# Hand-over from attention to the expert tiles, with rescheduled weight splitting, table building and scatters

A Trainium2 kernel in raw Bass, reviewed for correctness before it was run.

## The reference

~~~python
import numpy as np
import jax
import jax.numpy as jnp
def _softmax(x, axis=-1):
    return jax.nn.softmax(x, axis=axis)
def _gelu(x):
    return jax.nn.gelu(x, approximate=True)
def _silu(x):
    return jax.nn.silu(x)
def _sigmoid(x):
    return jax.nn.sigmoid(x)
def _layernorm(x, axis=-1, eps=1e-05):
    m = jnp.mean(x, axis=axis, keepdims=True)
    v = jnp.var(x, axis=axis, keepdims=True)
    return (x - m) / jnp.sqrt(v + eps)
def _scatter_add(tgt, idx, src, axis=0):
    return tgt.at[idx].add(src)
def _segment_sum(src, seg, n):
    return jax.ops.segment_sum(src, seg, n)
kernel_name = 'mk_seq_preln_d1_jaxref_r8_7d34bc'
def setup_inputs(seed: int=0):
    np.random.seed(seed)
    _w = jnp.asarray
    def _L0_attn_setup():
        import jax, jax.numpy as jnp
        import numpy as np
        key = jax.random.key(seed)
        k1, k2, k3 = jax.random.split(key, 3)
        N, S, D = (8, 256, 128)
        x = jax.random.normal(k1, (N, S, D), dtype=jnp.float32)
        std = np.sqrt(2.0 / D).astype(np.float32)
        w_lhs = jax.random.normal(k2, (1, 1, D), dtype=jnp.float32) * std
        w_rhs = jax.random.normal(k3, (1, 1, D), dtype=jnp.float32) * std
        return {'x': x, 'w_lhs': w_lhs, 'w_rhs': w_rhs}
    _L0_attn_in = _L0_attn_setup()
    def _L0_ffn_setup():
        import math
        import jax, jax.numpy as jnp
        import numpy as np
        TOP_K = 2
        _GELU_C = math.sqrt(2.0 / math.pi)
        def gelu_new(x):
            return 0.5 * x * (1.0 + jnp.tanh(_GELU_C * (x + 0.044715 * x * x * x)))
        key = jax.random.key(seed)
        ks = jax.random.split(key, 6)
        B, T, C, E, H = (2, 256, 128, 8, 512)
        s_in = 1.0 / math.sqrt(C)
        s_hid = 1.0 / math.sqrt(H)
        return {'x': jax.random.normal(ks[0], (B, T, C), dtype=jnp.float32), 'router_w': jax.random.normal(ks[1], (E, C), dtype=jnp.float32) * s_in, 'w_fc': jax.random.normal(ks[2], (E, C, H), dtype=jnp.float32) * s_in, 'b_fc': jax.random.normal(ks[3], (E, H), dtype=jnp.float32) * 0.02, 'w_proj': jax.random.normal(ks[4], (E, H, C), dtype=jnp.float32) * s_hid, 'b_proj': jax.random.normal(ks[5], (E, C), dtype=jnp.float32) * 0.02}
    _L0_ffn_in = _L0_ffn_setup()
    _d = {'L0_attn_x': _L0_attn_in['x'], 'L0_attn_w_lhs': _L0_attn_in['w_lhs'], 'L0_attn_w_rhs': _L0_attn_in['w_rhs'], 'L0_ffn_router_w': _L0_ffn_in['router_w'], 'L0_ffn_w_fc': _L0_ffn_in['w_fc'], 'L0_ffn_b_fc': _L0_ffn_in['b_fc'], 'L0_ffn_w_proj': _L0_ffn_in['w_proj'], 'L0_ffn_b_proj': _L0_ffn_in['b_proj']}
    _x0 = _d['L0_attn_x']
    _d['L0_attn_x'] = jax.random.normal(jax.random.fold_in(jax.random.key(seed), 1), (4, 1024, 128), dtype=_x0.dtype)
    del _x0
    return _d
def reference(L0_attn_x, L0_attn_w_lhs, L0_attn_w_rhs, L0_ffn_router_w, L0_ffn_w_fc, L0_ffn_b_fc, L0_ffn_w_proj, L0_ffn_b_proj):
    def _L0_attn_ref(x, w_lhs, w_rhs):
        import jax, jax.numpy as jnp
        import numpy as np
        lhs = x * w_lhs
        rhs = x * w_rhs
        scores = jnp.einsum('nsd,ntd->nst', lhs, rhs)
        attn = jax.nn.softmax(scores, axis=2)
        return jnp.einsum('nst,ntd->nsd', attn, x)
    def _L0_ffn_ref(x, router_w, w_fc, b_fc, w_proj, b_proj):
        import math
        import jax, jax.numpy as jnp
        import numpy as np
        TOP_K = 2
        _GELU_C = math.sqrt(2.0 / math.pi)
        def gelu_new(x):
            return 0.5 * x * (1.0 + jnp.tanh(_GELU_C * (x + 0.044715 * x * x * x)))
        B, T, C = x.shape
        E = router_w.shape[0]
        N = B * T
        xf = x.reshape(N, C)
        logits = xf @ router_w.T
        probs = jax.nn.softmax(logits, axis=-1)
        topk_probs, topk_idx = jax.lax.top_k(probs, TOP_K)
        topk_probs = topk_probs / jnp.sum(topk_probs, axis=-1, keepdims=True)
        combine = jnp.zeros((N, E), dtype=x.dtype).at[jnp.arange(N)[:, None], topk_idx].add(topk_probs)
        h = gelu_new(jnp.einsum('nc,ech->neh', xf, w_fc) + b_fc)
        out = jnp.einsum('neh,ehc->nec', h, w_proj) + b_proj
        y = jnp.einsum('nec,ne->nc', out, combine)
        return y.reshape(B, T, C)
    x = L0_attn_x
    x = x + _L0_attn_ref(_layernorm(x, axis=-1), L0_attn_w_lhs, L0_attn_w_rhs)
    x = x + _L0_ffn_ref(_layernorm(x, axis=-1), L0_ffn_router_w, L0_ffn_w_fc, L0_ffn_b_fc, L0_ffn_w_proj, L0_ffn_b_proj)
    return x
_drawn_inputs = setup_inputs
def setup_inputs(seed=0):
    import zlib
    import numpy as np
    out = dict(_drawn_inputs(seed))
    spreads = {}
    factors = {'L0_ffn_b_fc': 6.116, 'L0_ffn_b_proj': 4.093}
    for name, (base, spread) in spreads.items():
        noise = np.random.default_rng([zlib.crc32(name.encode()), seed]).standard_normal(out[name].shape)
        drawn = base * np.exp(spread * noise) if base else spread * noise
        out[name] = jnp.asarray(drawn.astype(out[name].dtype))
    for name, factor in factors.items():
        out[name] = (out[name] * factor).astype(out[name].dtype)
    return out
~~~

## The kernel before

This version passed the check below.

Parts that the change does not touch are left out, as marked.

~~~python
import math
from contextlib import ExitStack
import concourse.bass as bass
from concourse import mybir
P = 128
F32 = mybir.dt.float32
F32R = mybir.dt.float32r
F16 = mybir.dt.float16
U32 = mybir.dt.uint32
I32 = mybir.dt.int32
ALU = mybir.AluOpType
ACT = mybir.ActivationFunctionType
AX_X = mybir.AxisListType.X
RMAX = bass.bass_isa.ReduceOp.max
EPS = 1e-5
TOP = 2.0 ** 14
TO_WHOLE = 1.5 * 2.0 ** 23
def preln_attention_moe(nc, x, w_lhs, w_rhs, router_wT, w_fc, b_fc, w_proj, b_proj, out):
    NT = x.shape[1]
    D = x.shape[2]
    E = router_wT.shape[1]
    HID = w_fc.shape[2]
    HC = HID // P
    B = 4
    BT = NT // B
    S = BT * P
    N = NT * P
    K = 2
    ROW = D + 4
    NUMBER, FIRST_EXPERT, GATES = D, D + 1, D + 2
    H = 2
    W = H * P
    NB = 8
    FULL = 3 * NB
    NTILES = FULL + (K * N + E * (P - 1)) // P - H * FULL
    TURNS = -(-NTILES // NB)
    NTABLE = TURNS * NB
    for n in (2, 3, 4):
        assert (K * n * S - E * (W - 1)) // W >= (n - 1) * NB
    GROUPS = [slice(0, NB), slice(NB, 2 * NB), slice(2 * NB, FULL), slice(FULL, NTABLE)]
    ORDER = list(range(FULL - 4))
# ... lines 42 to 47 left out
    NH = 4
    NR = 2 * NB
    slots = nc.dram_tensor("slots", [E * N, ROW], F32, kind="Internal").ap()
    SPARE = K * N + E * W
    results = nc.dram_tensor("results", [SPARE + NTABLE * W, D], F32, kind="Internal").ap()
    assert D == P and NT % (B * 8) == 0 and E == 8
    with ExitStack() as ctx:
        def sb(name, shape, dt):
            return ctx.enter_context(nc.sbuf_tensor(name, shape, dt))
        def sem(name):
            return ctx.enter_context(nc.semaphore(name))
        TU = BT // 2
        UNITS = 2 * B
        HALF = TU * P
        AUG = D + 1 + E
        RING = 12
        assert HALF == 512 and TU == 4
        ROUNDS = [(b * BT + half * TU, b * BT + half * TU + TU) if b == B - 2 else (b * BT, (b + 1) * BT)
                  for b in range(B) for half in range(2 if b == B - 2 else 1)]
        ROUNDS_BY = [sum(stop <= (b + 1) * BT for _, stop in ROUNDS) for b in range(B)]
# ... lines 68 to 179 left out
        bank = [ctx.enter_context(nc.psum_tensor(f"bank{i}", [P, 512], F32)) for i in range(2)]
        sc_ps = ctx.enter_context(nc.psum_tensor("sc_ps", [P, 4, 512], F32))
        av_ps = ctx.enter_context(nc.psum_tensor("av_ps", [P, 2, 512], F32))
# ... lines 183 to 284 left out
        N_CONSTS = 24 + len(GROUPS) + len(ends)
        FIRST = [(r, c) for r in range(TU) for c in range(2)]
        SECOND = [(4, 0), (5, 0), (4, 1), (6, 0), (5, 1), (7, 0), (6, 1), (7, 1)]
        BLOCKS = FIRST + SECOND
        MAXES = len(FIRST) + len(SECOND)
        EXPS = 2 * BT
# ... lines 291 to 305 left out
        SCORED_WITH = {9: 2, 11: 4, 13: 6}
        SCORED = [n for n in range(MAXES) if n not in SCORED_WITH]
        SHIFTS = BT + TU
        GROUP = 4
# ... lines 310 to 325 left out
        PIECES = BT
# ... lines 327 to 330 left out
        def per(ap, n):
            return ap.unsqueeze(2).to_broadcast([P, n, E])
        def make_table(eng, link, settle, group):
            of = GROUPS[group]
            last_group = group + 1 == len(GROUPS)
# ... lines 336 to 416 left out
            turns = slice(of.start // NB, of.stop // NB)
            link(eng.tensor_tensor(digits[:, turns, :], e_.rearrange("p (i a) -> p i a", a=NB),
                                   digit[:, :].unsqueeze(1).to_broadcast([P, n // NB, NB]), ALU.mult))
            yield
            settle()
            link(eng.tensor_reduce(turn_number[:, turns], digits[:, turns, :], AX_X, ALU.add))
            yield
            settle()
            link(eng.tensor_copy(turn_experts[:, turns], turn_number[:, turns]))
            yield
            settle()
            if group == 0:
                link(eng.tensor_tensor(used[:, :], capped[:, 1, :], capped[:, 0, :], ALU.subtract))
                yield
                settle()
            elif not last_group:
                link(eng.tensor_tensor(used[:, :], used[:, :], capped[:, 1, :], ALU.add))
                yield
# ... lines 435 to 437 left out
                settle()
            eng.scalar_tensor_tensor(out=tile_start[:, of], in0=e_, scalar=float(N), in1=last, op0=ALU.mult, op1=ALU.add).then_inc(table_made, 1)
        def halves_of(k):
            return H if ORDER[k] < FULL else 1
        def returned_by(k):
            return 16 * sum(halves_of(j) for j in range(k % NR, k, NR))
        def run_each_tile(load_experts, step, lag, between):
            opened = set()
            for k in range(NTILES):
                turn = ORDER[k] // NB
                if turn not in opened:
                    if 0 < turn < len(GROUPS):
                        between(turn)
                    load_experts(turn)
                    opened.add(turn)
                step(k, k % NB)
            for k in range(NTILES, NTILES + lag):
                step(k, k % NB)
        DIGIT = E.bit_length() - 1
        def no_experts(turn):
            pass
        def expert_loader(engine, digits):
            def load_experts(turn):
                digits[turn] = engine.value_load(turn_experts[0:1, turn:turn + 1], min_val=0, max_val=E ** NB - 1)
            return load_experts
        def expert_of(digits, k):
            turn, place = divmod(ORDER[k], NB)
            return (digits[turn] >> (DIGIT * place)) & (E - 1)
        def up_ps(k, c):
            return sc_ps[:, 2 * (k % 2) + c // 2, (c % 2) * W:(c % 2) * W + halves_of(k) * P]
        def tile_there(k):
            return 0 <= k < NTILES
        def up_at(k):
            return k + 1
        def turned_at(k):
            return max(k - 1, 1)
        LATE = NTILES - 5
        def down_done(k):
            return (late_down, k - LATE + 1) if k >= LATE else (stepped, k + 4)
        @block.sync
        def _(sp):
            sp.dma_start(res[:, 0:TU, :], x[:, 0:TU, :]).then_inc(x0_in, 16)
            sp.dma_start(res[:, TU:BT, :], x[:, TU:BT, :]).then_inc(x_in[0], 16)
            sp.dma_start(w_d[:, 0:1], w_lhs).then_inc(w_in, 16)
            sp.dma_start(w_d[:, 1:2], w_rhs).then_inc(w_in, 16)
            sp.dma_start(rwT[:, :], router_wT).then_inc(rw_in, 16)
            for b in range(1, B):
                sp.dma_start(res[:, b * BT:(b + 1) * BT, :], x[:, b * BT:(b + 1) * BT, :]).then_inc(x_in[b], 16)
            sp.dma_start(bfc[:, :, :], b_fc).then_inc(small_in, 16)
            sp.dma_start(bpr[:, :, :], b_proj.unsqueeze(0).to_broadcast([P, E, D])).then_inc(small_in, 16)
            sp.dma_start(raw_fc[:, :], w_fc.rearrange("c e h -> c (e h)")).then_inc(wfc_in, 16)
            sp.dma_start(raw_proj[:, :], w_proj.rearrange("p e c d -> p (e c d)")).then_inc(wpr_in, 16)
            sp.wait_ge(emptied, 32)
            for a in range(2):
                sp.wait_ge(dispatched[a], 16 * K * BT)
            sp.wait_ge(table_made, 1)
            def more_dispatched(group):
                if group < 3:
                    sp.wait_ge(dispatched[group - 1], 16 * K * 2 * BT)
                sp.wait_ge(table_made, group + 1)
            def load(k, a):
                rows = halves_of(k) * P
                start = sp.value_load(tile_start[0:1, ORDER[k]:ORDER[k] + 1], min_val=0, max_val=E * N - rows)
                if k >= NB:
                    if k < NB + 3:
                        sp.wait_ge(stepped, turned_at(k - NB))
                    sp.wait_ge(row_made, k - NB + 2)
                sp.dma_start(xs[a][:, 0:halves_of(k), :],
                             slots[bass.ds(start, rows), :].rearrange("(p h) r -> p h r", h=halves_of(k))).then_inc(xs_in[a], 16)
            run_each_tile(no_experts, load, 0, more_dispatched)
            for a in range(NR):
                sp.wait_ge(returned[a], 16 * sum(halves_of(k) for k in range(a, NTILES, NR)))
            both = results[0:K * N, :].rearrange("(p t k) d -> p t (k d)", p=P, k=K)
            for u in range(2 * B):
# ... lines 512 to 518 left out
        def _(pool):
# ... lines 520 to 590 left out
            EMPTY_PIECES = -(-E * H * ROW // HID)
# ... lines 592 to 597 left out
            def store_empty(half):
# ... lines 599 to 601 left out
                pool.dma_start(first[:, of, :], empty[:, of, :, :].rearrange("p e h r -> p e (h r)")).then_inc(emptied, 16)
            def dispatch(b, i):
                t, k = divmod(i, K)
                n = b * BT + t
# ... lines 606 to 617 left out
            PACE_OWN = (11, 12, 13, 14, 15)
            PACE_MAX = (0, 2, 4)
            PACE_NEXT = (0, 1, 2, 3, 4, 5, 6, 7)
            SCATTERS = K * BT
            assert len(PACE_OWN) + len(PACE_MAX) + len(PACE_NEXT) == SCATTERS
            def dispatch_own(b, part):
                for i, n in enumerate(PACE_OWN):
                    if (i >= 2) != part:
                        continue
                    pool.wait_ge(exp_made, exp_at(b + 1, n))
                    dispatch(b, i)
            def dispatch_max(b):
                for i, n in enumerate(PACE_MAX):
                    pool.wait_ge(max_made, maxed_at(b + 2, n))
                    dispatch(b, len(PACE_OWN) + i)
            def dispatch_next(b, part):
                for i, n in enumerate(PACE_NEXT):
                    if i // 4 == part:
                        pool.wait_ge(exp_made, exp_at(b + 2, n))
                        dispatch(b, len(PACE_OWN) + len(PACE_MAX) + i)
            for u in range(4):
                scale(u)
            for b in range(B):
# ... lines 641 to 645 left out
                if b == B - 1:
                    dispatch_max(b - 2)
                    gate_powers(ROUNDS_BY[b - 1] - 2)
                    dispatch_next(b - 2, 0)
                if b >= 1:
                    scale_ln2(2 * b - 1)
                if b >= 2:
                    dispatch_next(b - 2, 1)
                if b >= 1:
                    gate_powers(ROUNDS_BY[b - 1] - 1)
                if b == 1:
                    beside_sums(2 * b)
                    for i in range(3, EMPTY_PIECES):
                        low_part(i)
                    clear_empty()
                    for half in range(2):
                        store_empty(half)
                if b == B - 2:
                    beside_sums(2 * b)
                    for i in range(EMPTY_PIECES, PIECES):
                        low_part(i)
                    dispatch_own(b - 1, 0)
                if b == 0:
                    pool.wait_ge(peak_made, 1)
                    pool.partition_all_reduce(peaks[:, :], peak[:, :], P, RMAX).then_inc(peaks_made, 1)
                if b + 2 < B:
                    scale(2 * b + 4)
                    scale(2 * b + 5)
                if b == 0:
                    low_part(0)
                    low_part(1)
                if b + 1 < B:
                    scale_ln2(2 * b)
                if b == 1:
                    dispatch_own(b - 1, 0)
                if b >= 1 and b + 1 < B:
                    dispatch_own(b - 1, 1)
            for i in range(5):
                dispatch(B - 2, i)
            scale_ln2(2 * B - 2)
            for i in range(5, 11):
                dispatch(B - 2, i)
            scale_ln2(2 * B - 1)
            for i in range(11, 15):
                dispatch(B - 2, i)
            gate_powers(len(ROUNDS) - 1)
            for i in range(15, SCATTERS):
                dispatch(B - 2, i)
            LAST_SCATTERS = {6: range(0, 8), 7: range(8, SCATTERS)}
            def give_back(k, a):
                pool.wait_ge(row_made, k + 1)
                pool.wait_ge(gated_made, k + 1)
                for h in range(halves_of(k)):
                    pool.indirect_dma_start(out=results[:, :], out_offset=bass.IndirectOffsetOnAxis(ap=result_row[a][:, h:h + 1], axis=0),
                                            in_=gated[a][h], in_offset=None).then_inc(returned[a], 16)
            def step(k, a):
                for i in LAST_SCATTERS.get(k, ()):
                    dispatch(B - 1, i)
                if k >= 4:
                    if k < NTILES - 6:
                        pool.wait_ge(stepped, up_at(k))
                    give_back(k - 4, (k - 4) % NR)
            run_each_tile(no_experts, step, 4, lambda group: None)
        @block.scalar
        def _(act):
            def normalise(u, t):
                act.wait_ge(shift_made, u + 1)
                b = u // 2
                if b >= 2:
                    act.wait_ge(av_done, attended_at(EXPS * (b - 1) - 1))
                act.activation(h_aug[:, b % 2, (u % 2) * TU + t, 0:D], res[:, token_tile(u, t), :], ACT.Identity,
                               bias=shift[:, u % 2, t:t + 1], scale=rstd[:, u % 2, t:t + 1]).then_inc(h_made, 1)
# ... lines 718 to 730 left out
            def exponent(b, n):
# ... lines 732 to 734 left out
                else:
                    act.wait_ge(again_shifted, TU * b + n - SHIFTS + 1)
                if m >= RING:
                    act.wait_ge(av_done, attended_at(m - RING))
# ... lines 739 to 748 left out
            def high_h2(u):
# ... lines 750 to 754 left out
                act.activation(high, h2[:, :, :], ACT.Copy).then_inc(h2hi_made, 1)
            def split_weights(i):
                raw, hi, lo = piece(i)
                if i == 0:
# ... lines 759 to 768 left out
            for b in range(B):
                if b == 1:
                    split_weights(0)
                    split_weights(1)
                keep_again(b, 0)
                if b == 1:
                    split_weights(2)
                keep_again(b, 1)
                if b >= 1:
# ... lines 778 to 781 left out
                    make_h2(2 * b - 2, 2)
                keep_again(b, 3)
                if b >= 1:
                    make_h2(2 * b - 2, 3)
                keep_rows(2 * b)
                for n in range(BT):
                    exponent(b, n)
                    if n == 0 and b >= 1:
                        high_h2(2 * b - 2)
                    if n in (1, 2, 3, 4) and b + 1 < B:
                        u, t = divmod(2 * (n - 1), TU)
                        normalise(2 * b + 2 + u, t)
                        normalise(2 * b + 2 + u, t + 1)
                    if n in (3, 5) and b == 1:
                        split_weights((n + 3) // 2)
                    if n in (3, 5, 7) and b == B - 2:
                        split_weights((n + 7) // 2)
                    if n >= BT - 2 and b >= 1:
                        for t in (0, 1) if n == BT - 2 else (2, 3):
                            make_h2(2 * b - 1, t)
                        if n == BT - 1:
                            high_h2(2 * b - 1)
                keep_rows(2 * b + 1)
                for n in range(BT, EXPS):
                    if n == BT + 1 and b + 1 < B:
                        high_parts(2 * b + 2)
                    if n == BT + 5 and b + 1 < B:
                        high_parts(2 * b + 3)
                    exponent(b, n)
            act.wait_ge(small_in, 32)
            digits = {}
            def copy_xT(k, a):
                if k < 2:
                    act.wait_ge(first_turned, k + 1)
                else:
                    act.wait_ge(stepped, turned_at(k))
                n = 2 * halves_of(k) * P
                act.activation(xT[:, a % NH, 0:n], bank[a % 2][:, :].bitcast(F16)[:, 0:n], ACT.Copy).then_inc(xT_made, 1)
            def gelu(k, a):
                e = expert_of(digits, k)
                act.wait_ge(stepped, up_at(k))
                if k >= NH:
                    act.wait_ge(*down_done(k - NH))
                for c in range(HC):
                    ins = act.activation(hid[:, a % NH, c, 0:halves_of(k) * P], up_ps(k, c), ACT.Gelu_apprx_tanh,
                                         bias=bfc[:, e, c:c + 1], scale=scale_down[:, 0:1])
                ins.then_inc(gelu_done, 1)
            def step(k, a):
                if tile_there(k + 2):
                    copy_xT(k + 2, (a + 2) % NB)
                if tile_there(k):
                    gelu(k, a)
                if k < 2:
# ... lines 835 to 841 left out
            act.activation(gelu_ready[:, :], scale_down[:, 0:1], ACT.Gelu_apprx_tanh)
            act.wait_ge(table_made, 1)
            copy_xT(0, 0)
            copy_xT(1, 1)
            for t in range(2):
                make_h2(2 * B - 2, t)
            run_each_tile(expert_loader(act, digits), step, 0, lambda group: act.wait_ge(table_made, group + 1))
        @block.tensor
        def _(pe):
# ... lines 851 to 886 left out
            def spread_rows():
                pe.matmul(bank[1][:, :], ones_r[:, :], neg_rows[:, :], start=True, stop=True, skip_group_check=True).then_inc(rows_spread, 1)
            def attend(b, n, parts=range(TU)):
                m = EXPS * b + n
                if 0 in parts:
# ... lines 892 to 924 left out
            for b in range(B):
# ... lines 926 to 932 left out
                else:
                    pe.wait_ge(again_shifted, TU * b)
                    for t in range(TU):
                        attend(b - 1, 12, (t,))
# ... lines 937 to 991 left out
                if b == B - 1:
                    pe.wait_ge(ranks_kept, ROUNDS_BY[b - 1] - 1)
                score(b, 11)
                shift_scores(4)
                pe.wait_ge(exp_made, exp_at(b, 2))
                score(b, 12)
                attend(b, 2)
                pe.wait_ge(max_made, maxed_at(b, 11))
                shift_scores(5)
                attend(b, 3)
                pe.wait_ge(exp_made, exp_at(b, 3))
                score(b, 13)
                shift_scores(6)
                pe.wait_ge(exp_made, exp_at(b, 4))
                score(b, 14)
                attend(b, 4)
                pe.wait_ge(max_made, maxed_at(b, 13))
                shift_scores(7)
# ... lines 1010 to 1012 left out
                if b >= 1:
                    rank_round(ROUNDS_BY[b - 1] - 1)
                attend(b, 5)
                attend(b, 6)
                pe.wait_ge(exp_made, exp_at(b, 7))
                turn_negs(2 * b + 1)
                attend(b, 7)
                pe.wait_ge(rows_made, 2 * b + 2)
                shift_scores(8)
                if b >= 1:
                    pe.wait_ge(ranks_kept, ROUNDS_BY[b - 1])
                spread_rows()
                if b + 1 < B:
                    turn_h(2 * b + 2)
                shift_scores(9)
                shift_scores(10)
                shift_scores(11)
                pe.wait_ge(res_made, 2 * b + 1)
                pe.wait_ge(lgpart_made, 2 * b + 1)
                attend(b, 8)
                attend(b, 9)
                attend(b, 10)
                if b + 1 < B:
                    parts_made(2 * b + 2)
                    turn_h(2 * b + 3)
                attend(b, 11)
            for n in range(12, EXPS):
                attend(B - 1, n)
            digits, expert = {}, {}
            def turn_slots(k, a):
                pe.wait_ge(xs_in[a], 16 * (k // NB + 1))
                if k >= 2:
                    pe.wait_ge(xT_made, k - 1)
                o = bank[a % 2][:, :].bitcast(F16)
                w = halves_of(k) * P
                for part in range(2):
                    for h in range(halves_of(k)):
                        x = xs[a][:, h, :].bitcast(F16)[:, part * D:(part + 1) * D]
                        mm = pe.transpose(o[:, part * w + h * P:part * w + (h + 1) * P], x, ident16[:, :])
                if k < 2:
                    mm.then_inc(first_turned, 1)
            def up(k, a):
                e = expert[k] = expert_of(digits, k)
                pe.wait_ge(xT_made, k + 1)
                if k >= 2:
                    pe.wait_ge(gelu_done, k - 1)
                w = halves_of(k) * P
                for c in range(HC):
                    o = up_ps(k, c)
                    of = slice(c * P, (c + 1) * P)
                    pe.matmul(o, wfc_hi[:, e, of], xT[:, a % NH, 0:w], start=True, stop=False, skip_group_check=True)
                    pe.matmul(o, wfc_hi[:, e, of], xT[:, a % NH, w:2 * w], start=False, stop=False, skip_group_check=True)
                    mm = pe.matmul(o, wfc_lo[:, e, of], xT[:, a % NH, 0:w], start=False, stop=True, skip_group_check=True)
                mm.then_inc(stepped, 1)
            def down(k, a):
# ... lines 1068 to 1071 left out
                    pe.wait_ge(lgpart_made, 2 * B)
                if k == 3:
                    pe.wait_ge(ranks_kept, len(ROUNDS))
                if k >= 2:
                    pe.wait_ge(biased_made, k - 1)
                for h in range(halves_of(k)):
                    rows = slice(h * P, (h + 1) * P)
                    o = av_ps[:, a % 2, h * D:(h + 1) * D]
                    for c in range(HC):
                        mm = pe.matmul(o, hid[:, a % NH, c, rows], wpr[:, e, c, :], start=(c == 0 and h == 0), stop=(c == HC - 1), skip_group_check=True)
                if k >= LATE:
                    mm.then_inc(late_down, 1)
            def step(k, a):
                if tile_there(k + 2):
                    turn_slots(k + 2, (a + 2) % NB)
                if tile_there(k):
                    up(k, a)
                if k >= 2:
                    down(k - 2, (a - 2) % NB)
                if k == 4:
                    pe.wait_ge(biased_made, 2)
                    rank_round(len(ROUNDS) - 1)
            pe.wait_ge(w_split, PIECES)
            pe.wait_ge(wpr_in, 16)
            pe.wait_ge(table_made, 1)
            turn_slots(0, 0)
            turn_slots(1, 1)
            run_each_tile(expert_loader(pe, digits), step, 2, lambda group: pe.wait_ge(table_made, group + 1))
        @block.vector
        def _(dve):
            def take_stats(u):
                if u < 2:
                    dve.wait_ge((x0_in, x_in[0])[u], 16)
                else:
                    dve.wait_ge(x_in[u // 2], 16)
                for t in range(TU):
                    ins = dve.bn_stats(stats[:, u % 2, t, :], res[:, token_tile(u, t), :])
                ins.then_inc(stats_made, 1)
                dve.wait_ge(stats_made, u + 1)
                if u >= 2:
                    dve.wait_ge(mean_turned, u - 1)
                for t in range(TU):
                    ins = dve.bn_aggr(moments[:, u % 2, t, :], stats[:, u % 2, t, :])
# ... lines 1115 to 1152 left out
            def join_peaks():
                dve.wait_ge(piece_peaks, PIECES)
                dve.tensor_reduce(peak[:, :], piece_peak[:, :], AX_X, ALU.max).then_inc(peak_made, 1)
            def find_scales():
                dve.wait_ge(peaks_made, 1)
# ... lines 1158 to 1162 left out
                link(dve.tensor_scalar(scale_down[:, :], pow2[:, :], 1.0 / TOP, None, ALU.mult))
            def row_max(b, n):
                r, c = BLOCKS[n]
                if n in SCORED_WITH:
                    dve.wait_ge(shifted, shifted_at(b, SCORED_WITH[n]))
                else:
                    dve.wait_ge(scored, scored_at(b, n))
                dve.tensor_reduce(neg_piece[:, r // TU, r % TU, c:c + 1], block_bank(n), AX_X, ALU.max, negate=True).then_inc(max_made, 1)
            def shift_again(b, r):
                dve.wait_ge(rows_spread, b + 1)
                dve.wait_ge(again_kept, TU * b + r + 1)
                dve.tensor_tensor(again[:, r, :], again[:, r, :], bank[1][:, :], ALU.add).then_inc(again_shifted, 1)
            def join_max(u):
                b, half = divmod(u, 2)
# ... lines 1177 to 1186 left out
            def add_attention(u):
                b, half = divmod(u, 2)
                dve.wait_ge(av_done, attended_at(EXPS * b + (7, 15)[half]))
                dve.reciprocal(inv_sum[:, half, :], att[:, :, D]).then_inc(inv_made, 1)
                dve.wait_ge(inv_made, u + 1)
# ... lines 1192 to 1208 left out
            def take_moments2(u):
# ... lines 1210 to 1218 left out
                dve.tensor_scalar(var2[:, u % 2, :], moments2[:, u % 2, :, 1], EPS, None, ALU.add).then_inc(ln2_var, 1)
            def split_h2(u):
                b = u // 2
                dve.wait_ge(h2hi_made, u + 1)
# ... lines 1223 to 1233 left out
            def settle():
                dve.wait_ge(dve_chain, chain[0])
            def picks(r):
                mine = within(r)
                n = mine.stop - mine.start
# ... lines 1239 to 1276 left out
            def keep_ranks(r):
# ... lines 1278 to 1284 left out
                dve.wait_ge(ranks_made, r + 1)
                dve.tensor_tensor(next_slot[:, :], next_slot[:, :], rank_ps[:, n - E:n], ALU.add).then_inc(ranks_kept, 1)
            def find_slots(r):
                at, mine = slice(*ROUNDS[r]), within(r)
# ... lines 1289 to 1308 left out
                dve.tensor_copy(rows[:, :, NUMBER], row_id[:, at]).then_inc(meta_made, 1)
            first_table = make_table(dve, note, settle, 0)
            dve.memset(busy[:, :], 1.0).then_inc(busy_made, 1)
            for u in range(2):
# ... lines 1313 to 1321 left out
                dve.tensor_scalar(h_aug[:, 0, TU + t, 0:D], res[:, token_tile(1, t), :], rstd[:, 1, t:t + 1], shift[:, 1, t:t + 1],
                                  ALU.mult, ALU.add).then_inc(second_h_made, 1)
            take_spread(1)
            low_parts(0)
            low_parts(1)
            def steps(of, n):
                for _ in range(n):
                    next(of, None)
            for b in range(B):
                for n in range(8):
                    if b == 0 or n >= 1:
                        row_max(b, n)
                    if b >= 1 and n == 1:
                        take_moments2(2 * b - 2)
                    if b == B - 1 and 1 <= n < 5:
                        steps(early, (1, 2, 2, 2)[n - 1])
                    if b == B - 1 and n == 5:
                        find_gap(ROUNDS_BY[b - 1] - 2)
                join_max(2 * b)
                if b < 2:
                    take_stats((2, 6)[b])
                if b == B - 1:
                    steps(first_table, 7)
                row_max(b, 8)
                if b == 0:
                    keep_hrw(0)
                    take_stats(3)
                if b >= 1:
                    add_attention(2 * b - 1)
                row_max(b, 9)
                if b >= 1:
                    add_logits(2 * b - 1)
                else:
                    find_peaks(0)
                row_max(b, 10)
                if b >= 1:
                    if b == B - 1:
                        keep_ranks(ROUNDS_BY[b - 1] - 2)
                        find_slots(ROUNDS_BY[b - 1] - 2)
                    split_h2(2 * b - 2)
                    take_stats2(2 * b - 1)
                else:
                    find_peaks(1)
                    find_peaks(2)
                row_max(b, 11)
                if b >= 1:
                    take_moments2(2 * b - 1)
                    choose = picks(ROUNDS_BY[b - 1] - 1)
                    steps(choose, 3)
                else:
                    find_peaks(3)
                row_max(b, 12)
                if b >= 1:
                    steps(choose, 5)
                else:
                    find_peaks(4)
                    find_peaks(5)
                row_max(b, 13)
                if b >= 1:
                    steps(choose, 5)
                else:
                    find_peaks(6)
                row_max(b, 14)
                if b == 0:
                    find_peaks(7)
                row_max(b, 15)
                join_max(2 * b + 1)
                if b >= 1:
                    find_gap(ROUNDS_BY[b - 1] - 1)
                    keep_ranks(ROUNDS_BY[b - 1] - 1)
                if b == 0:
                    join_peaks()
                if b + 1 < B:
                    take_spread(2 * b + 2)
                    take_spread(2 * b + 3)
                if b < 2:
                    take_stats((4, 7)[b])
                if b == B - 2:
                    dve.wait_ge(ranks_kept, ROUNDS_BY[1])
                    steps(first_table, 5)
                if b == B - 1:
                    steps(first_table, 8)
                add_attention(2 * b)
                for r in range(TU) if b == B - 1 else (0, 1):
                    shift_again(b, r)
                if b == B - 1:
                    steps(first_table, 20)
                    find_slots(ROUNDS_BY[b - 1] - 1)
                if b + 1 < B:
                    if b == 1:
                        split_h2(2 * b - 1)
                    low_parts(2 * b + 2)
                    for r in (2, 3):
                        shift_again(b, r)
                if b == 0:
                    take_stats(5)
                if b + 1 < B:
                    low_parts(2 * b + 3)
                if b == 0:
                    find_scales()
                if b == B - 2:
                    split_h2(2 * b - 1)
                if 1 <= b < B - 1:
                    find_slots(b - 1)
                if b + 1 < B:
                    add_logits(2 * b)
                    if b == B - 2:
                        early = picks(ROUNDS_BY[b] - 2)
                        steps(early, 6)
                    row_max(b + 1, 0)
                    take_stats2(2 * b)
                    keep_hrw(b + 1)
                if b == B - 1:
                    split_h2(2 * b - 1)
                    take_stats2(2 * b)
                    take_moments2(2 * b)
                    add_logits(2 * b)
            dve.wait_ge(table_made, 1)
            second_table = make_table(dve, note, settle, 1)
            steps(second_table, 8)
            add_attention(2 * B - 1)
            add_logits(2 * B - 1)
            late_table = make_table(dve, note, settle, 2)
            small_table = make_table(dve, note, settle, 3)
            last = len(ROUNDS) - 1
            choose = picks(last)
            digits = {}
            def keep_rows(k, a):
                dve.wait_ge(xs_in[a], 16 * (k // NB + 1))
# ... lines 1451 to 1464 left out
                dve.tensor_tensor(row_gate[:, a, 0:n], gate_parts[:, a, 0, 0:n], gate_parts[:, a, 1, 0:n], ALU.add)
                dve.tensor_tensor(result_row[k % NR][:, 0:n], chosen_row[:, a, 0:n], spare_row[:, at, 0:n], ALU.max).then_inc(row_made, 1)
            def add_bias(k, a):
                e, n = expert_of(digits, k), halves_of(k)
                dve.wait_ge(*down_done(k))
                o = av_ps[:, a % 2, 0:n * D].rearrange("p (h d) -> p h d", h=n)
                y = biased[:, a % NH, 0:n, :]
                dve.tensor_tensor(y, o, bpr[:, bass.ds(e, 1), :].to_broadcast([P, n, D]), ALU.add).then_inc(biased_made, 1)
            def gate(k, a):
# ... lines 1474 to 1478 left out
                ins.then_inc(gated_made, 1)
            def step(k, a):
                if k == 0:
                    take_stats2(2 * B - 1)
# ... lines 1483 to 1501 left out
                if k >= 3:
                    add_bias(k - 3, (a - 3) % NB)
                    gate(k - 3, (a - 3) % NB)
            run_each_tile(expert_loader(dve, digits), step, 3, lambda group: dve.wait_ge(table_made, group + 1))
            for u in range(2 * B):
                r = res[:, u * TU:(u + 1) * TU, :]
# ... lines 1508 to 1513 left out
_INS = ['L0_attn_x', 'L0_attn_w_lhs', 'L0_attn_w_rhs', 'L0_ffn_router_w', 'L0_ffn_w_fc', 'L0_ffn_b_fc',
        'L0_ffn_w_proj', 'L0_ffn_b_proj']
def kernel(**inputs):
# ... lines 1517 to 1535 left out
    for name, a in laid.items():
        a = _np.ascontiguousarray(a)
        arrays[f"in_{name}_dram"] = a
        args.append(nc.dram_tensor(f"in_{name}_dram", a.shape, _mybir.dt.from_np(a.dtype), kind="ExternalInput").ap())
    out = nc.dram_tensor("out_0_dram", laid["x"].shape, _mybir.dt.float32, kind="ExternalOutput").ap()
# ... lines 1541 to 1545 left out
~~~

## The change

The change fills idle time where the last batch's attention meets the expert phase. The tensor engine turns the first two slot tiles and runs the first up-projection between the last attention blocks, so the ACT copies and gelu start earlier. The last three weight pieces are split in the last batch instead of the one before. The first tile table, the early expert choice, one scatter and the high parts are moved to places where their engines have slack.

~~~diff
--- before.py
+++ after.py
@@ -457,9 +457,10 @@
         def no_experts(turn):
             pass
         def expert_loader(engine, digits):
             def load_experts(turn):
-                digits[turn] = engine.value_load(turn_experts[0:1, turn:turn + 1], min_val=0, max_val=E ** NB - 1)
+                if turn not in digits:
+                    digits[turn] = engine.value_load(turn_experts[0:1, turn:turn + 1], min_val=0, max_val=E ** NB - 1)
             return load_experts
         def expert_of(digits, k):
             turn, place = divmod(ORDER[k], NB)
             return (digits[turn] >> (DIGIT * place)) & (E - 1)
@@ -469,9 +470,9 @@
             return 0 <= k < NTILES
         def up_at(k):
             return k + 1
         def turned_at(k):
-            return max(k - 1, 1)
+            return max(k - 1, 1 if k < 2 else 2)
         LATE = NTILES - 5
         def down_done(k):
             return (late_down, k - LATE + 1) if k >= LATE else (stepped, k + 4)
         @block.sync
@@ -659,12 +660,14 @@
                         low_part(i)
                     clear_empty()
                     for half in range(2):
                         store_empty(half)
-                if b == B - 2:
+                if b == B - 1:
+                    dispatch(B - 2, 0)
                     beside_sums(2 * b)
                     for i in range(EMPTY_PIECES, PIECES):
                         low_part(i)
+                if b >= 1 and b + 1 < B:
                     dispatch_own(b - 1, 0)
                 if b == 0:
                     pool.wait_ge(peak_made, 1)
                     pool.partition_all_reduce(peaks[:, :], peak[:, :], P, RMAX).then_inc(peaks_made, 1)
@@ -675,13 +678,11 @@
                     low_part(0)
                     low_part(1)
                 if b + 1 < B:
                     scale_ln2(2 * b)
-                if b == 1:
-                    dispatch_own(b - 1, 0)
                 if b >= 1 and b + 1 < B:
                     dispatch_own(b - 1, 1)
-            for i in range(5):
+            for i in range(1, 5):
                 dispatch(B - 2, i)
             scale_ln2(2 * B - 2)
             for i in range(5, 11):
                 dispatch(B - 2, i)
@@ -793,26 +794,26 @@
                         normalise(2 * b + 2 + u, t)
                         normalise(2 * b + 2 + u, t + 1)
                     if n in (3, 5) and b == 1:
                         split_weights((n + 3) // 2)
-                    if n in (3, 5, 7) and b == B - 2:
-                        split_weights((n + 7) // 2)
+                    if n in (1, 2, 3) and b == B - 1:
+                        split_weights(4 + n)
                     if n >= BT - 2 and b >= 1:
                         for t in (0, 1) if n == BT - 2 else (2, 3):
                             make_h2(2 * b - 1, t)
                         if n == BT - 1:
                             high_h2(2 * b - 1)
                 keep_rows(2 * b + 1)
                 for n in range(BT, EXPS):
-                    if n == BT + 1 and b + 1 < B:
+                    if n == BT + 2 and b + 1 < B:
                         high_parts(2 * b + 2)
                     if n == BT + 5 and b + 1 < B:
                         high_parts(2 * b + 3)
                     exponent(b, n)
             act.wait_ge(small_in, 32)
             digits = {}
             def copy_xT(k, a):
-                if k < 2:
+                if k < 3:
                     act.wait_ge(first_turned, k + 1)
                 else:
                     act.wait_ge(stepped, turned_at(k))
                 n = 2 * halves_of(k) * P
@@ -1035,9 +1036,9 @@
                 if b + 1 < B:
                     parts_made(2 * b + 2)
                     turn_h(2 * b + 3)
                 attend(b, 11)
-            for n in range(12, EXPS):
+            for n in (12, 13):
                 attend(B - 1, n)
             digits, expert = {}, {}
             def turn_slots(k, a):
                 pe.wait_ge(xs_in[a], 16 * (k // NB + 1))
@@ -1048,9 +1049,9 @@
                 for part in range(2):
                     for h in range(halves_of(k)):
                         x = xs[a][:, h, :].bitcast(F16)[:, part * D:(part + 1) * D]
                         mm = pe.transpose(o[:, part * w + h * P:part * w + (h + 1) * P], x, ident16[:, :])
-                if k < 2:
+                if k < 3:
                     mm.then_inc(first_turned, 1)
             def up(k, a):
                 e = expert[k] = expert_of(digits, k)
                 pe.wait_ge(xT_made, k + 1)
@@ -1083,21 +1084,27 @@
                     mm.then_inc(late_down, 1)
             def step(k, a):
                 if tile_there(k + 2):
                     turn_slots(k + 2, (a + 2) % NB)
-                if tile_there(k):
+                if 0 < k < NTILES:
                     up(k, a)
                 if k >= 2:
                     down(k - 2, (a - 2) % NB)
                 if k == 4:
                     pe.wait_ge(biased_made, 2)
                     rank_round(len(ROUNDS) - 1)
+            load_experts = expert_loader(pe, digits)
             pe.wait_ge(w_split, PIECES)
-            pe.wait_ge(wpr_in, 16)
             pe.wait_ge(table_made, 1)
+            pe.wait_ge(again_shifted, TU * B)
             turn_slots(0, 0)
             turn_slots(1, 1)
-            run_each_tile(expert_loader(pe, digits), step, 2, lambda group: pe.wait_ge(table_made, group + 1))
+            attend(B - 1, 14)
+            load_experts(0)
+            up(0, 0)
+            attend(B - 1, 15)
+            pe.wait_ge(wpr_in, 16)
+            run_each_tile(load_experts, step, 2, lambda group: pe.wait_ge(table_made, group + 1))
         @block.vector
         def _(dve):
             def take_stats(u):
                 if u < 2:
@@ -1333,16 +1340,18 @@
                         row_max(b, n)
                     if b >= 1 and n == 1:
                         take_moments2(2 * b - 2)
                     if b == B - 1 and 1 <= n < 5:
-                        steps(early, (1, 2, 2, 2)[n - 1])
+                        if n == 1:
+                            early = picks(ROUNDS_BY[b - 1] - 2)
+                        steps(early, (2, 3, 3, 5)[n - 1])
                     if b == B - 1 and n == 5:
                         find_gap(ROUNDS_BY[b - 1] - 2)
                 join_max(2 * b)
                 if b < 2:
                     take_stats((2, 6)[b])
                 if b == B - 1:
-                    steps(first_table, 7)
+                    steps(first_table, 10)
                 row_max(b, 8)
                 if b == 0:
                     keep_hrw(0)
                     take_stats(3)
@@ -1395,41 +1404,40 @@
                     take_spread(2 * b + 2)
                     take_spread(2 * b + 3)
                 if b < 2:
                     take_stats((4, 7)[b])
-                if b == B - 2:
-                    dve.wait_ge(ranks_kept, ROUNDS_BY[1])
-                    steps(first_table, 5)
                 if b == B - 1:
-                    steps(first_table, 8)
+                    steps(first_table, 20)
                 add_attention(2 * b)
                 for r in range(TU) if b == B - 1 else (0, 1):
                     shift_again(b, r)
                 if b == B - 1:
-                    steps(first_table, 20)
                     find_slots(ROUNDS_BY[b - 1] - 1)
+                if b == B - 2:
+                    dve.wait_ge(ranks_kept, 2)
+                    steps(first_table, 3)
                 if b + 1 < B:
-                    if b == 1:
+                    if b >= 1:
                         split_h2(2 * b - 1)
                     low_parts(2 * b + 2)
+                if b == B - 2:
+                    steps(first_table, 3)
+                if b + 1 < B:
                     for r in (2, 3):
                         shift_again(b, r)
+                if b == B - 2:
+                    steps(first_table, 3)
                 if b == 0:
                     take_stats(5)
                 if b + 1 < B:
                     low_parts(2 * b + 3)
                 if b == 0:
                     find_scales()
-                if b == B - 2:
-                    split_h2(2 * b - 1)
                 if 1 <= b < B - 1:
                     find_slots(b - 1)
                 if b + 1 < B:
+                    row_max(b + 1, 0)
                     add_logits(2 * b)
-                    if b == B - 2:
-                        early = picks(ROUNDS_BY[b] - 2)
-                        steps(early, 6)
-                    row_max(b + 1, 0)
                     take_stats2(2 * b)
                     keep_hrw(b + 1)
                 if b == B - 1:
                     split_h2(2 * b - 1)
~~~

## The check

The check is the build for the chip, then a run in the instruction-level simulator with its race detector on. The run must end, and the outputs must be finite and agree with the reference within bounds. The ways it can end:

A. it passes
B. a data race: two accesses to the same memory (SBUF, PSUM or DRAM) that nothing orders, a PSUM bank conflict among them
C. a semaphore race: a wait that different increments can meet, or an increment or clear that is not ordered with a wait and can change what the wait sees
D. deadlock or hang: instructions wait on each other for ever, whether the build finds the cycle, the simulator stops, or the run times out
E. NaN or inf turns up in an output or on the way
F. wrong values: finite, but they differ from the reference by more than the check allows
G. a read of memory that was never written or still holds another tile's data, or an access out of bounds
H. the build refuses the kernel: no space, an operand or instruction that the hardware rules do not allow, or a check of the builder such as low-precision accumulation
I. the chip stops the program with an error

## The review, before the run

**Tensor engine hand-over (most rewritten).** The new order is attend 12, 13, `turn_slots(0)`, `turn_slots(1)`, attend 14, `up(0)`, attend 15, then the steps.
- `bank[1]`: `shift_again` reads it on DVE and `turn_slots(1)` overwrites it. Attend 13 only proves two of the last four shifts. The new `pe.wait_ge(again_shifted, TU * B)` waits for all 16, which closes this.
- `sc_ps` banks 0 and 1: `up(0)` writes them. Exponents from 12 on wait on `again_shifted` and take `again`. The last PSUM score readers are therefore exponents up to 11, which attend 11 has consumed.
- `av_ps`: attends 14 and 15 continue an accumulation there. The Trainium skill's PSUM page says a starting matmul clears status bits only in its own bank. `up(0)` and the transposes use other banks. `down(0)` still runs in step 2, and its `lgpart_made` wait is kept.

**Counts on `stepped` and `first_turned`.** `turn_slots(2)` now runs after `up(0)` and before `up(1)`, so `stepped >= 1` no longer covers it.
- `copy_xT(2)` waits `first_turned >= 3`, and three increments exist (`k < 3`).
- `turned_at` gives 1, 1, 2, 2, 3 for k = 0 to 4. This matches the new order for the SP reloads of xs 0 to 2 and for `copy_xT(3)` onwards.
- `up` is skipped only at k = 0, so `up_at(k) = k + 1` and `down_done` still hold.
- `load_experts(0)` runs once, after `table_made`. The dictionary test prevents a second load.

**Cycle at the hand-over.** PE needs `w_split` 8, the table, and xs 0 and 1 before attend 14. Pool's pieces 5–7 need ACT's splits at n = 1, 2, 3 of the last batch (`4 + n` gives 5, 6, 7). They also follow `dispatch(B - 2, 0)` and `beside_sums(6)`. The batch-2 metadata, halves and `add_attention(6)` come from DVE's loop, before `add_attention(7)` needs attend 15. ACT finishes exponents 14 and 15 before `copy_xT(0)`. No cycle is found.

**`row_max(b + 1, 0)` before `add_logits(2 * b)`.** PE waits `lgpart_made >= 2b + 1` before attend 8, and score (b+1, 0) comes later. This would deadlock if `add_logits` made that increment. The earlier version ran `low_parts(2b + 3)` before `add_logits(2b)`. Those parts need `turn_h(2b + 3)`, which follows attend 10. That version would then have hung, so the increment must come earlier, in `add_attention`. The swap is safe.

**Step counts.** The early picks took 6+1+2+2+2 = 13 and now take 2+3+3+5 = 13, both ending at n = 4 before `find_gap`. The first table had 5+7+8+20 = 40 calls and now has 9+10+20 = 39. If it needed exactly 40, `table_made` would never rise. The text, at three to four lines a step, suggests about 25 to 32. Its wait for two ranked rounds remains, and 19 calls precede `keep_ranks(2)`.

**Pool order.** `dispatch_own(0, 0)` now precedes `scale(6)` and `scale(7)`, which feed `normalise` only in batch 2. `dispatch(B - 2, 0)` is removed from the later loop (`range(1, 5)`), so `dispatched[0]` still reaches 512. Batch 2 reuses batch 0's semaphore, as before. The guard against early counts is out of view, inside unchanged code.

**High parts one exponent later.** Attend 9 needs only exponent 9. Attend 10 waits exponent 10, after the copy, and `parts_made` follows. No cycle.

**Numerics.** No arithmetic, layout or dtype changes.

**Least trust.** The first table's 39 calls come first. Next is any hidden sharing of SBUF between `xT`, `hid` or `xs` and the exponent ring or the raw weights, since gelu 0 can now overlap attend 15. `empty` seems to overlay early raw pieces, so sharing exists, though pieces 5–7 lie outside it. Last is `beside_sums(6)`, a new argument to a helper not shown; its earlier calls look like pacing on the current batch's first half.

Chances: A 0.73, B 0.08, C 0.03, D 0.10, E 0.01, F 0.02, G 0.01, H 0.01, I 0.01.
Forecast: A

## The result

The version passed the check. It also gave the right result on a Trainium2 chip.

## An earlier try

An earlier version of this change failed with a data race:

~~~text
PsumBankConflict: PSUM bank conflict (core 0): Activation READ(bank0) and the earlier PE WRITE(bank0) both use PSUM bank 0, partitions 0-31, and nothing orders them: the earlier instruction is PE instruction #708 and engine Activation is only synchronized with PE instructions through #700. Two engines may not access one 2048-byte PSUM bank within the same 32-partition quadrant at the same time, reads included and whether or not their bytes overlap (here partitions 0-127 on PE and 0-127 on Activation): the bank is one single-ported RAM per partition and the hardware does not arbitrate. On trn2 the NEFF runs to completion and NRT reports TRAINIUM_NC_ERROR_TYPE_PSUM_COLLISION (NRT_EXEC_COMPLETED_WITH_ERR, code 1004), a colliding read can return corrupted data and a colliding Activation or DVE write is mostly dropped; measured for every pairing of a PE write, an Activation read or write and a DVE read or write in one block, clean across quadrants and across banks. Order the two with a semaphore wait, or put them on different banks. (neuron-cc's scheduler fences such pairs, in a pass concourse does not run; Tile serializes the accesses to each PSUM bank.)
[cut]
~~~

From that version to this one:

~~~diff
--- before.py
+++ after.py
@@ -465,19 +465,19 @@
             turn, place = divmod(ORDER[k], NB)
             return (digits[turn] >> (DIGIT * place)) & (E - 1)
         def up_ps(k, c):
             return sc_ps[:, 2 * (k % 2) + c // 2, (c % 2) * W:(c % 2) * W + halves_of(k) * P]
         def tile_there(k):
             return 0 <= k < NTILES
         def up_at(k):
             return k + 1
         def turned_at(k):
-            return max(k - 1, 1)
+            return max(k - 1, 1 if k < 2 else 2)
         LATE = NTILES - 5
         def down_done(k):
             return (late_down, k - LATE + 1) if k >= LATE else (stepped, k + 4)
         @block.sync
         def _(sp):
             sp.dma_start(res[:, 0:TU, :], x[:, 0:TU, :]).then_inc(x0_in, 16)
             sp.dma_start(res[:, TU:BT, :], x[:, TU:BT, :]).then_inc(x_in[0], 16)
             sp.dma_start(w_d[:, 0:1], w_lhs).then_inc(w_in, 16)
             sp.dma_start(w_d[:, 1:2], w_rhs).then_inc(w_in, 16)
@@ -806,19 +806,19 @@
                 for n in range(BT, EXPS):
                     if n == BT + 2 and b + 1 < B:
                         high_parts(2 * b + 2)
                     if n == BT + 5 and b + 1 < B:
                         high_parts(2 * b + 3)
                     exponent(b, n)
             act.wait_ge(small_in, 32)
             digits = {}
             def copy_xT(k, a):
-                if k < 2:
+                if k < 3:
                     act.wait_ge(first_turned, k + 1)
                 else:
                     act.wait_ge(stepped, turned_at(k))
                 n = 2 * halves_of(k) * P
                 act.activation(xT[:, a % NH, 0:n], bank[a % 2][:, :].bitcast(F16)[:, 0:n], ACT.Copy).then_inc(xT_made, 1)
             def gelu(k, a):
                 e = expert_of(digits, k)
                 act.wait_ge(stepped, up_at(k))
                 if k >= NH:
@@ -1044,19 +1044,19 @@
                 pe.wait_ge(xs_in[a], 16 * (k // NB + 1))
                 if k >= 2:
                     pe.wait_ge(xT_made, k - 1)
                 o = bank[a % 2][:, :].bitcast(F16)
                 w = halves_of(k) * P
                 for part in range(2):
                     for h in range(halves_of(k)):
                         x = xs[a][:, h, :].bitcast(F16)[:, part * D:(part + 1) * D]
                         mm = pe.transpose(o[:, part * w + h * P:part * w + (h + 1) * P], x, ident16[:, :])
-                if k < 2:
+                if k < 3:
                     mm.then_inc(first_turned, 1)
             def up(k, a):
                 e = expert[k] = expert_of(digits, k)
                 pe.wait_ge(xT_made, k + 1)
                 if k >= 2:
                     pe.wait_ge(gelu_done, k - 1)
                 w = halves_of(k) * P
                 for c in range(HC):
                     o = up_ps(k, c)
~~~

## Which parts matter

Each of these was run through the same check:

- the change without its part at lines 1052 to 1099 (from `if k < 2:`) of the kernel before: failed with a data race ("PsumBankConflict: PSUM bank conflict (core 0): PE WRITE(bank1) and the earlier DVE READ(bank1) both use PSUM bank 1, partitions 0-31, and nothing orders them: the earlier instruction is DVE instruction #456 and engine PE is only synchronized with DVE instructions through #454. Two engines may not access one 2048-byte PSUM bank within the same 32-partition quadrant at the same time, reads included and whether or not their bytes overlap (here partitions 0-127 on DVE and 0-127 on PE): the bank is one single-ported RAM per partition and the hardware does not")
- the change without its part at lines 1408 to 1431 (from `steps(first_table, 20)`) of the kernel before: gave wrong values ("output 0 (4, 1024, 128): relative error 1.692e-01 (under 2e-2 is asked for); farthest at (2, 228, 117): -2.7198469638824463 for 0.329382061958313")

## Why

Both reported races arise at the hand-over. PE now runs attends 12 and 13, `turn_slots(0, 0)`, `turn_slots(1, 1)`, attend 14, `up(0, 0)`, attend 15, and then the steps.

**Bank 0, tile 2.** ACT's `copy_xT(2)` reads `bank[0]`, which `turn_slots(2)` fills. Before the change, step 0 ran `turn_slots(2)` and then `up(0)`, so `stepped >= 1` covered the transposes. Now `up(0)` raises `stepped` to 1 first, and step 0 has no `up`. The earlier try still used `max(k - 1, 1)`, which is 1 for k = 2. It failed with "Activation READ(bank0) and the earlier PE WRITE(bank0)". Its report says ACT was synchronised with PE through #700 while the write was #708.

This version has `turn_slots(2)` raise `first_turned` (`if k < 3:`), and `copy_xT(2)` waits for 3, which is exactly the number of increments. For k ≥ 3, step k−2 still runs `turn_slots(k)` before `up(k - 2)`, so `stepped >= k - 1` remains a valid proof.

**xs[2].** SP uses the same function for its reloads: `sp.wait_ge(stepped, turned_at(k - NB))`. For k = 10 the old value 1 no longer proves that `turn_slots(2)` has read `xs[2]`. The new value 2 does, because `up(1)` follows that read. The earlier try stopped at bank 0, so this second use of the function alone was not run.

**Bank 1.** The four `shift_again` calls of the last batch read `bank[1]`, and `turn_slots(1)` overwrites it. Exponent 13 waits for `TU * b + n - SHIFTS + 1` = 12 + 13 − 12 + 1 = 14 shifts, and there are 16. Formerly attends 14 and 15 also stood in front of `turn_slots`.

Now `pe.wait_ge(again_shifted, TU * B)` waits for all 16. The run without lines 1052 to 1099 kept the shortened loop `for n in (12, 13)` but lost this wait, and attends 14 and 15 with it. It reported PE writing bank 1 against DVE #456, with synchronisation only through #454. The shifts are one instruction each and consecutive, so that gap fits the two that attend 13 leaves uncovered.

**Waits that could have hung.** `up(0)` runs once, because step 0 now tests `0 < k < NTILES`, so `stepped` still equals k + 1 after `up(k)`. The passing run shows that the moved attends, weight pieces and scatter close no cycle. It also shows that 39 calls (3 + 3 + 3 + 10 + 20) are enough to finish the first table, where the old schedule made 40.

**DVE schedule.** The run without lines 1408 to 1431 gave finite wrong values, relative error 0.169. That mixture differs from the full change in at least two ways:
- `early = picks(...)` is created in batch B−2 and stepped six times. It is then created again at n == 1 and stepped 13 more, so part of the choice is repeated.
- The nine early table calls and their wait on `ranks_kept` are gone. Only ten calls, instead of 19, come before `keep_ranks` of the next round changes `next_slot`. The kernel before made 12 there.

Either could give wrong numbers: the first if a pick alters its own input, the second if a late table step reads `next_slot`. Much of both bodies is left out, and neither was run alone. The worst element lies in batch 2, whose first half the early picks handle, but one position does not settle it. The run does show that these moves belong together.

The later `high_parts`, the moved `split_h2` and the swap of `row_max` with `add_logits` were not run separately.

## On a chip

The version gave the right result on a Trainium2 chip. One correct run does not itself prove the ordering: the Trainium skill's PSUM page says that colliding reads can return wrong data near the edge of the overlap even without the error. The ordering argument rests on the waits in the code and on the simulator's race detector.

## The review in hindsight

The forecast was right. Its central step was "`turn_slots(2)` now runs after `up(0)` and before `up(1)`, so `stepped >= 1` no longer covers it", followed through to `first_turned >= 3` and the new `turned_at` values. The earlier try failed at exactly that point. "Attend 13 only proves two of the last four shifts" is also borne out by the run that stopped at DVE #456 with synchronisation only through #454.

One part was thin. The first table was treated mainly as a number of calls, 39 against 40. The review noted that 19 calls come before `keep_ranks(2)`, but it did not compare this with the old 5 + 7 = 12, nor ask what a call on the wrong side of `next_slot` would do. The run that left out part of the DVE reschedule gave wrong values, so position in that schedule, or the restart of `early`, matters as well as the count.

## What to carry to other kernels

When an instruction that raises a semaphore moves ahead of other work on its engine, list every wait on that count, on all engines, and ask what each one used to prove besides the instruction itself. When work moves in front of a wait that incidentally ordered a PSUM bank, put the number of accesses still open beside the number that the remaining wait proves. When a generator's steps are spread over a schedule, check that it is created once, before its first step, and where each step falls against the updates of what it reads; here a schedule changed only in part ran to the end with wrong values.
